# A change to a kernel

A Trainium2 kernel in raw Bass. Each change is traced through the code before it is run; then its result is given, and at the end why.

## The inputs

The reference program's inputs, by name, type and shape:

~~~text
x: float32 [4, 512, 512]
itok_BxS_13_99985: int32 [4, 512]
ctx_2048: float32 [4, 512, 512]
L0_attn_Wq: float32 [512, 512]
L0_attn_Wk: float32 [512, 512]
L0_attn_Wv: float32 [512, 512]
L0_attn_Wo: float32 [512, 512]
L0_ffn_w_gate: float32 [512, 2048]
L0_ffn_w_up: float32 [512, 2048]
L0_ffn_w_down: float32 [2048, 512]
~~~

## The kernel

This version passes the check below. Parts that the changes do not touch are left out, as marked.

~~~python
from contextlib import ExitStack
import concourse.bass as bass
from concourse import mybir
F32 = mybir.dt.float32
F32R = mybir.dt.float32r
BF16 = mybir.dt.bfloat16
F16 = mybir.dt.float16
I32 = mybir.dt.int32
ALU = mybir.AluOpType
ACT = mybir.ActivationFunctionType
AX = mybir.AxisListType
P = 128
# ... lines 13 to 15 left out
def wait_apart(eng, passed, waits):
    for sem, value in waits:
        eng.wait_ge(sem, value)
    eng.sem_inc(passed, 1)
def matmul3(pe, out, a, b, steps, first=0, last=None):
    chain = [(k, i, j) for k in range(steps) for i, j in ((0, 0), (0, 1), (1, 0))]
    last = len(chain) if last is None else last
    for n in range(first, last):
# ... lines 24 to 30 stand in the diff
    HD = D // HEADS
    SLOTS = P // HD
    HPT = P // HD
# ... lines 34 to 37 left out
    RP = 4
    scale = 1.0 / float(T) ** 0.5
    wh, wl = w_split
    with ExitStack() as ctx:
        def sb(name, shape, dt):
            return ctx.enter_context(nc.sbuf_tensor(name, shape, dt))
        def sem(name):
            return ctx.enter_context(nc.semaphore(name))
        x_turned = x_raw[:, :].rearrange("p (k t) -> p k t", k=KT)
        x_res = x_raw[:, :].rearrange("p (r d) -> p r d", r=NB)
        x_hl = [sb("x_hi", [P, KT, T], F32R), sb("x_lo", [P, KT, T], F32R)]
# ... lines 49 to 73 left out
        x1 = [sb(f"x1_{i}", [P, D], F32) for i in range(2)]
# ... lines 75 to 77 left out
        ln = LayerNorm(nc, ctx, "ln1", D)
        bank = [ctx.enter_context(nc.psum_tensor(f"bank{i}", [P, 512], F32)) for i in range(8)]
        S, TP, OB, PJ = bank[0:3], bank[3:5], bank[5:7], bank[7]
        VB, SF, OT, WB = bank[0:4], (bank[3], bank[5], bank[6]), bank[5:7], (bank[4], bank[7])
        SR, TR, OR = len(S), len(TP), len(OB)
# ... lines 83 to 85 left out
        s_xh = sem("s_xh")
        s_xl = sem("s_xl")
# ... lines 88 to 112 left out
        s_ot = sem("s_ot")
        s_oth = sem("s_oth")
        s_otl = sem("s_otl")
# ... lines 116 to 122 stand in the diff
                  8: (38, 2), 9: (45, 2), 10: (52, 2), 11: (59, 3)}
        pieces = {}
        for g, (first, n) in starts.items():
            for i in range(0, 3 * KT, n):
                pieces[first + i // n] = (g, i, i + n)
        split_at = {first + 3 * KT // n: g for g, (first, n) in starts.items()}
# ... lines 129 to 134 left out
        def norm_heads(eng, side, b, m):
            per_batch = (NM - 1, 1)[side]
            n = (b * per_batch + (m if side == 0 else 0)) * 5
            hs = slice(m * HPT, (m + 1) * HPT)
            count = [0]
            def link(ins):
                count[0] += 1
                ins.then_inc(s_t[side], 1)
                eng.wait_ge(s_t[side], n + count[0])
            eng.wait_ge(s_e, b * UPB + (m + 1) * UPM)
            eng.wait_ge(s_c, b * NM + m + 1)
            eng.wait_ge(s_oe, b * NM + m + 1)
# ... lines 147 to 158 left out
            ins = eng.tensor_tensor(o_raw[:, :, hs, :], o_raw[:, :, hs, :],
# ... lines 160 to 162 left out
        PRIMED = 1
        block = ctx.enter_context(nc.Block())
        @block.gpsimd
        def _(pool):
            pool.sem_inc(s_scattered, PRIMED)
            pool.memset(zero[:, :], 0.0).then_inc(s_const, 1)
            pool.memset(mask[:, :], 1.0).then_inc(s_const, 1)
            ln.start(pool)
            route.start(pool)
            pool.memset(ones_bf[:, :], 1.0).then_inc(s_const, 1)
            pool.memset(minus_one[:, :], -1.0).then_inc(s_const, 1)
            for r in range(NB):
                pool.memset(n_up[:, r, :], float((NB - 1 - r) * P)).then_inc(s_const, 1)
            pool.wait_ge(s_const, 4 + NB)
            pool.affine_select(out=mask[:, T - P:T], in_=mask[:, T - P:T], compare_op=ALU.is_ge, fill=0.0,
                               base=0, pattern=[[-1, P]], channel_multiplier=1).then_inc(s_const, 1)
            pool.wait_ge(s_zero, 16)
            pool.wait_ge(route.s_idx_all, 1)
            with pool.Fori(0, B) as b:
                pool.tensor_copy(idx[:, :], idx_all[:, bass.ds(b * NB, NB)]).then_inc(s_idx, 1)
                for m in range(NM - 1):
                    norm_heads(pool, 0, b, m)
                for n in range(NB + 1):
                    if n < NB:
                        ln.rstd(pool, b * NB + n, n)
                    if n > 0:
                        r = n - 1
                        wait_apart(pool, ln.s_passed[1],
                                   [(s_x1, PRIMED + b * NB + r + 1)] + [(s_idx, b + 1)] * (r == 0))
                        pool.indirect_dma_start(sorted_rows, bass.IndirectOffsetOnAxis(idx[:, r:r + 1], 0),
                                                x1[r % 2][:, :], None).then_inc(s_sc[r % 2], 16)
                wait_apart(pool, s_scattered, [(s_sc[i], (b + 1) * (NB // 2) * 16) for i in range(2)])
        NCONST = 5 + NB
        @block.sync
        def _(sp):
# ... lines 198 to 210 left out
            def batch(b, more):
                if more:
                    wait_apart(sp, s_passed_sp, [(s_xl, (b + 1) * KT)])
                    sp.wait_ge(s_z, PRIMED + b * NB)
                    sp.dma_start(x_turned, x_t[b + 1]).then_inc(s_xraw, 16)
                for g in range(G_AHEAD, 2 * NM):
                    stack_up(b, g)
                sp.wait_ge(s_xl, (b + 1 + more) * KT)
                if not more:
                    sp.wait_ge(s_z, PRIMED + b * NB)
                sp.dma_start(x_res, x_rows[b]).then_inc(s_xres, 16)
                if not more:
                    sp.wait_ge(s_pj, B * 2 * NM)
                    for e in range(len(context.raw)):
                        context.load(sp, e)
# ... lines 226 to 236 stand in the diff
            sp.wait_ge(s_const, NCONST)
            tiles = sorted_rows.rearrange("(t p) d -> p t d", p=P)
            zeros = zero[:, :].unsqueeze(1).broadcast_to([P, sorted_rows.shape[0] // P, D])
            sp.dma_start(tiles, zeros).then_inc(s_zero, 16)
# ... lines 241 to 248 stand in the diff
                m, side = g // 2 % NM, g % 2
                if first == 0:
                    pe.wait_ge(s_xl, (b + 1 + g // (2 * NM)) * KT)
                    pe.wait_ge(s_pjl, b * 2 * NM + g)
                ins = matmul3(pe, PJ[:, :], lambda k, i: (wh, wl)[i][side][:, k, m * P:(m + 1) * P],
                              lambda k, j: x_hl[j][:, k, :], KT, first, last)
                if last == 3 * KT:
                    ins.then_inc(s_pj, 1)
# ... lines 257 to 265 left out
            def transposes(b, u):
                _, _, r = units[u]
# ... lines 268 to 270 left out
                for j in range(r + 1):
                    ins = pe.transpose(TP[u % TR][:, j * P:(j + 1) * P], probs[u % RP][:, j * P:(j + 1) * P],
                                       ident[:, :])
                ins.then_inc(s_T, 1)
            def values(b, u):
# ... lines 276 to 283 left out
                for n, (j, half, part) in enumerate(chain):
                    p = (pt_hi, pt_lo)[half][u % RP][:, j * P:(j + 1) * P]
                    ins = pe.matmul(out, p, v3[:, j, part, c:c + HD], start=(n == 0), stop=(n == len(chain) - 1))
# ... lines 287 to 290 left out
            def v_sums(b):
                pe.wait_ge(s_v2, (b + 1) * NB)
                for n in range(NB - 1):
                    for part in range(3):
                        ins = pe.matmul(SF[n][:, :], ones_bf[:, :], v3[:, NB - 1 - n, part, :],
                                        start=(part == 0), stop=(part == 2))
                    ins.then_inc(s_sf, 1)
            def turn_heads(b, r):
# ... lines 299 to 303 left out
                for k in range(KT):
                    ins = pe.transpose(OT[r % 2][:, k * P:(k + 1) * P],
# ... lines 306 to 348 left out
        def _(act):
            def split_proj(b, g):
# ... lines 351 to 353 left out
                act.activation(qk_hl[side][0][:, :], PJ[:, :], ACT.Copy,
                               scale=(scale if side == 0 else 1.0)).then_inc(s_pjh, 1)
# ... lines 356 to 363 left out
            def hi(b, u):
                _, _, r = units[u]
# ... lines 366 to 431 left out
        def _(dve):
# ... lines 433 to 458 left out
            def lo(b, u):
                _, _, r = units[u]
                dve.wait_ge(s_hi, b * UPB + u + 1)
                dve.tensor_tensor(pt_lo[u % RP][:, 0:cols(r)], TP[u % TR][:, 0:cols(r)],
                                  pt_hi[u % RP][:, 0:cols(r)], ALU.subtract).then_inc(s_lo, 1)
# ... lines 464 to 477 left out
            def v_above(b):
                for n in range(NB - 1):
# ... lines 480 to 483 left out
                    else:
                        dve.wait_ge(s_sfe, b * (NB - 1) + n)
                        dve.tensor_tensor(v_tail[:, r, :], SF[n][:, :], v_tail[:, r + 1, :],
                                          ALU.add).then_inc(s_sfe, 1)
# ... lines 488 to 494 left out
            def add_x(b, r):
                dve.wait_ge(s_wo, b * NB + r + 1)
                dve.wait_ge(s_xres, (b + 1) * 16)
                dve.wait_ge(s_x1, PRIMED + b * NB + max(r - 1, 0))
# ... lines 499 to 505 stand in the diff
                    dve.wait_ge(s_sc[r % 2], (b * (NB // 2) + r // 2) * 16)
                ln.scale(dve, z[r % 2], x1[r % 2], b * NB + r, r, s_x1)
            def batch(b, more):
                for u in range(-AHEAD_MAX, UPB - AHEAD_LO):
                    if u + AHEAD_MAX < UPB:
                        maxima(b, u + AHEAD_MAX)
                    if u + AHEAD_LO >= 0:
                        lo(b, u + AHEAD_LO)
# ... lines 514 to 532 left out
                if not more:
                    dve.wait_ge(s_vp, B * NB)
# ... lines 535 to 548 left out
class LayerNorm:
    def __init__(self, nc, ctx, name, D, ring=4):
        self.D = D
        sb = lambda n, shape: ctx.enter_context(nc.sbuf_tensor(f"{name}_{n}", shape, F32))
        self.stats = sb("stats", [P, ring, 6])
        self.mv = sb("mv", [P, ring, 2])
        self.var = sb("var", [P, ring, 1])
        self.r = sb("r", [P, ring, 1])
        self.half = sb("half", [P, 1])
        self.s_half = ctx.enter_context(nc.semaphore(f"{name}_s_half"))
        self.s_passed = [ctx.enter_context(nc.semaphore(f"{name}_s_passed{i}")) for i in range(2)]
        self.s_st = ctx.enter_context(nc.semaphore(f"{name}_s_stats"))
        self.s_mv = ctx.enter_context(nc.semaphore(f"{name}_s_mv"))
        self.s_ve = ctx.enter_context(nc.semaphore(f"{name}_s_ve"))
        self.s_r = ctx.enter_context(nc.semaphore(f"{name}_s_r"))
    def start(self, pool):
        pool.memset(self.half[:, :], -0.5).then_inc(self.s_half, 1)
    def statistics(self, dve, z, s_z, z_count, n, i):
        dve.wait_ge(s_z, z_count)
        dve.bn_stats(self.stats[:, i, :], z[:, :]).then_inc(self.s_st, 1)
        wait_apart(dve, self.s_passed[0], [(self.s_st, n + 1)])
        dve.bn_aggr(self.mv[:, i, :], self.stats[:, i, :]).then_inc(self.s_mv, 1)
    def scale(self, dve, z, out, n, i, s_out):
        dve.wait_ge(self.s_r, n + 1)
        dve.tensor_scalar(out[:, :], z[:, :], self.mv[:, i, 0:1], self.r[:, i, :], ALU.subtract,
                          ALU.mult).then_inc(s_out, 1)
    def rstd(self, pool, n, i):
        wait_apart(pool, self.s_passed[1], [(self.s_mv, n + 1)])
        pool.tensor_scalar(self.var[:, i, :], self.mv[:, i, 1:2], EPS, None, ALU.add).then_inc(self.s_ve, 1)
        pool.wait_ge(self.s_ve, n + 1)
        pool.tensor_tensor(self.r[:, i, :], self.var[:, i, :], self.half[:, :], ALU.pow).then_inc(self.s_r, 1)
class Route:
    def __init__(self, nc, ctx, tok_src, idx_all, tile_expert, N, E, VOCAB):
        NT = N // P
        NS = NT + E - 1
        self.NT, self.NS, self.E, self.per_expert = NT, NS, E, VOCAB // E
        self.tok_src, self.idx_all, self.tile_expert = tok_src, idx_all, tile_expert
        def sb(name, shape, dt=F32):
            return ctx.enter_context(nc.sbuf_tensor(name, shape, dt))
# ... lines 588 to 592 left out
        self.before = sb("before", [P, P], BF16)
# ... lines 594 to 612 left out
    def load(self, sp):
        sp.dma_start(self.tok[:, :], self.tok_src).then_inc(self.s_tok, 16)
    def start(self, pool):
        pool.memset(self.before[:, :], 1.0).then_inc(self.s_c, 1)
        pool.iota(self.tile_i[:, :], [[P, self.NS]], base=0, channel_multiplier=0).then_inc(self.s_c, 1)
        pool.wait_ge(self.s_c, 2)
        pool.affine_select(out=self.before[:, :], in_=self.before[:, :], compare_op=ALU.is_gt, fill=0.0, base=0,
                           pattern=[[1, P]], channel_multiplier=-1).then_inc(self.s_c, 1)
# ... lines 621 to 625 left out
        pe.matmul(tiles, ones, flat, start=True, stop=True).then_inc(self.s_m, 1)
    def chain(self, dve, inside, tiles):
        E, NT = self.E, self.NT
        ge, onehot, run, total, at, at2, base = self.ge, self.onehot, self.run, self.total, self.at, self.at2, self.base
        inside = inside.rearrange("p (e t) -> p e t", e=E)
        tiles = tiles.rearrange("p (e t) -> p e t", e=E)
        count = [0]
        def step(ins):
            count[0] += 1
            ins.then_inc(self.s_v, 1)
            dve.wait_ge(self.s_v, count[0])
# ... lines 637 to 678 left out
def prepare(nc, w_dram, w_split, ident, x_src, x_turned, s_xraw, D):
    KT = D // P
    wh, wl = w_split
    n_w = len(w_dram)
    with ExitStack() as ctx:
        raw = [ctx.enter_context(nc.sbuf_tensor(f"w_raw{i}", [P, KT, D], F32)) for i in range(n_w)]
# ... lines 685 to 687 left out
        block = ctx.enter_context(nc.Block())
        @block.sync
        def _(sp):
            for i in range(n_w):
                sp.dma_start(raw[i][:, :, :], w_dram[i]).then_inc(s_w[i], 16)
            sp.dma_start(x_turned, x_src).then_inc(s_xraw, 16)
        @block.gpsimd
        def _(pool):
            pool.memset(ident[:, :], 0.0).then_inc(s_id, 1)
            pool.wait_ge(s_id, 1)
            pool.affine_select(out=ident[:, :], in_=ident[:, :], compare_op=ALU.not_equal, fill=1.0, base=0,
                               pattern=[[-1, P]], channel_multiplier=1).then_inc(s_id, 1)
        @block.scalar
        def _(act):
            for i in range(n_w):
                act.wait_ge(s_w[i], 16)
                act.activation(wh[i], raw[i][:, :, :], ACT.Copy).then_inc(s_wh, 1)
        @block.vector
        def _(dve):
            for i in range(n_w):
                dve.wait_ge(s_wh, i + 1)
                dve.tensor_tensor(wl[i], raw[i][:, :, :], wh[i].bitcast(F32), ALU.subtract)
class ContextHalves:
    def __init__(self, nc, ctx, src, raw, hi, lo):
        self.src, self.raw, self.hi, self.lo = src, raw, hi, lo
        self.s_in = [ctx.enter_context(nc.semaphore(f"s_ctx{e}")) for e in range(len(raw))]
        self.s_hi = ctx.enter_context(nc.semaphore("s_mh"))
        self.s_lo = ctx.enter_context(nc.semaphore("s_ml"))
    def load(self, sp, e):
        sp.dma_start(self.raw[e], self.src[e]).then_inc(self.s_in[e], 16)
    def cut_hi(self, act, e):
        act.wait_ge(self.s_in[e], 16)
        act.activation(self.hi[:, e], self.raw[e], ACT.Copy).then_inc(self.s_hi, 1)
# ... lines 721 to 730 stand in the diff
    with ExitStack() as ctx:
        def sb(name, shape, dt=F32):
# ... lines 733 to 799 stand in the diff
                if not isinstance(n, int) or n > 1:
                    pe.wait_ge(s_gl, n - 1)
                for k in range(KT):
                    ins = pe.transpose(GB[i][:, k * P:(k + 1) * P], gu[i][:, k * P:(k + 1) * P], ident[:, :])
                ins.then_inc(s_gT, 1)
            def expert_of(n):
                return pe.value_load(tile_expert[0:1, bass.ds(n, 1)], min_val=0, max_val=E - 1)
# ... lines 807 to 813 stand in the diff
                if not isinstance(n, int) or n > 1:
# ... lines 815 to 827 stand in the diff
            tiles(pe, step)
            last(expert_of(NS - 1), NS - 1, 0)
        @block.scalar
        def _(act):
            def x_hi(n, i):
                act.wait_ge(s_xT, n + 1)
                if not isinstance(n, int) or n > 1:
# ... lines 835 to 850 stand in the diff
                act.activation(gt[0][i][:, :, :].rearrange("p k t -> p (k t)"), GB[i][:, :],
                               ACT.Copy).then_inc(s_gh, 1)
# ... lines 853 to 865 stand in the diff
        def _(dve):
            def lo(dst_hl, banks, i, s_in, s_out, n):
                dve.wait_ge(s_in, n + 1)
# ... lines 869 to 889 stand in the diff
    RING = 4
    def __init__(self, nc, ctx, D, J):
        KT = D // P
        self.raw = [ctx.enter_context(nc.sbuf_tensor(f"fw_raw{i}", [P, D], F32)) for i in range(self.RING)]
        self.gate_up = [[ctx.enter_context(nc.sbuf_tensor(f"{n}_{h}", [P, J, KT, P], F32R)) for h in ("hi", "lo")]
                        for n in ("wg", "wu")]
        self.s_raw = [ctx.enter_context(nc.semaphore(f"s_fraw{i}")) for i in range(self.RING)]
# ... lines 897 to 900 left out
    def load(self, sp, n, i, src):
        if not isinstance(n, int) or n >= self.RING:
            sp.wait_ge(self.s_lo, n - self.RING + 1)
        sp.dma_start(self.raw[i % self.RING][:, :], src).then_inc(self.s_raw[i % self.RING], 16)
    def cut_hi(self, act, n, i, dst):
        act.wait_ge(self.s_raw[i % self.RING], (n - i % self.RING) * (16 // self.RING) + 16)
        act.activation(dst, self.raw[i % self.RING][:, :], ACT.Copy).then_inc(self.s_hi, 1)
# ... lines 908 to 914 stand in the diff
    RW = TW // P
    CH = J * P
    NCH = I // CH
    NR = N // TW
# ... lines 919 to 921 left out
    xt = [b[:, 0:KT * N].rearrange("p (k n) -> p k n", k=KT) for b in big]
    with ExitStack() as ctx:
        def sb(name, shape, dt=F32):
            return ctx.enter_context(nc.sbuf_tensor(name, shape, dt))
        def sem(name):
            return ctx.enter_context(nc.semaphore(name))
        wg, wu = weights.gate_up
        wd = [sb(f"wd_{h}", [P, J, D], F32R) for h in ("hi", "lo")]
        sg = [sb(f"fsg{i}", [P, TW]) for i in range(2)]
        h = [sb(f"h{i}", [P, J, TW]) for i in range(2)]
        mag = sb("mag", [P, J, TW])
# ... lines 933 to 941 stand in the diff
        s_g, s_u, s_sg, s_h = sem("s_fg"), sem("s_fu"), sem("s_fsg"), sem("s_fh")
        s_mag, s_ch, s_hh, s_hl = sem("s_mag"), sem("s_ch"), sem("s_hh"), sem("s_hl")
        s_y, s_acc = sem("s_fy"), sem("s_facc")
        s_x3, s_out = sem("s_x3"), sem("s_fout")
# ... lines 946 to 952 stand in the diff
            body(0, True, False)
# ... lines 954 to 965 stand in the diff
        @block.sync
        def _(sp):
            def body(c, first, last):
                for j in range(J):
                    weights.load(sp, PIECES * c + GUP + j, j, down[c][:, j, :])
                if not last:
                    for i in range(GUP):
                        weights.load(sp, PIECES * (c + 1) + i, i, (gate, up)[i % 2][c + 1, i // 2])
            chunks(sp, body)
            for t in range(N // P):
                sp.wait_ge(s_x3, t + 1)
                sp.dma_start(out_rows[t], x2[:, t, :]).then_inc(s_out, 16)
            sp.wait_ge(s_out, N // P * 16)
# ... lines 979 to 1002 stand in the diff
                    ins = pe.transpose(YB[t % RW][:, k * P:(k + 1) * P], x2[:, t, k * P:(k + 1) * P], ident[:, :])
                ins.then_inc(s_xT, 1)
            def inner(c, v):
                r, j = v // J, v % J
                if isinstance(c, int) and c == 0 and j == 0:
                    pe.wait_ge(s_xTl, (r + 1) * RW)
                n = c * NR * J + v
                for m, (w, banks, s_read, s_done) in enumerate(((wg, GB, s_sg, s_g), (wu, UB, s_h, s_u))):
                    if r == 0:
                        pe.wait_ge(s_pl, PIECES * c + 2 * j + m + 1)
                    if not isinstance(n, int) or n >= 2:
                        pe.wait_ge(s_read, n - 1)
                    matmul3(pe, banks[v % 2][:, :], lambda k, i: w[i][:, j, k, :],
                            lambda k, i: xt[i][:, k, r * TW:(r + 1) * TW], KT).then_inc(s_done, 1)
            def outer(c, r, half=None):
                n = c * NR + r
                pe.wait_ge(s_pl, PIECES * c + PIECES)
                pe.wait_ge(s_hl, n + 1 + (half or 0))
                for t in range(RW) if half is None else range(half * RW // 2, (half + 1) * RW // 2):
                    if not isinstance(n, int) or n >= 1:
                        pe.wait_ge(s_acc, RW * (n - 1) + t + 1)
                    matmul3(pe, YB[t][:, :], lambda k, i: hs[i][:, k, t * P:(t + 1) * P],
                            lambda k, i: wd[i][:, k, :], J).then_inc(s_y, 1)
            def body(c, first, last):
                for v in range(NR * J):
                    inner(c, v)
                    if first:
                        if v in turned_at:
                            turn(turned_at[v])
                            turn(turned_at[v] + 1)
                    if v % J == J - 1 and (v > J or not first):
# ... lines 1034 to 1040 left out
        def _(act):
# ... lines 1042 to 1044 left out
            def turned_hi(t):
                act.wait_ge(s_xT, t + 1)
                act.activation(xt[0][:, :, t * P:(t + 1) * P],
                               YB[t % RW][:, :].rearrange("p (k t) -> p k t", k=KT), ACT.Copy).then_inc(s_xTh, 1)
# ... lines 1049 to 1054 left out
            def magnitudes(c, r, half=None):
# ... lines 1056 to 1060 left out
                act.activation(mag[:, :, tw], h[r % 2][:, :, tw], ACT.Abs).then_inc(s_mag, 1)
            def kept_hi(c, r, half=None):
# ... lines 1063 to 1065 left out
                act.wait_ge(s_y, RW * n)
                act.activation(hs[0][:, :, tw], h[r % 2][:, :, tw], ACT.Copy).then_inc(s_hh, 1)
            def body(c, first, last):
                for v in range(NR * J):
                    silu(c, v)
                    if first:
                        if v in turned_at:
                            turned_hi(turned_at[v])
                            turned_hi(turned_at[v] + 1)
                    if v % J == 0 and (v > 0 or not first):
                        kept_hi(*before(c, v, 1))
# ... lines 1077 to 1086 stand in the diff
                    if v > (NR - 1) * J and not last:
                        j = v - (NR - 1) * J - 1
                        for i in (2 * j, 2 * j + 1):
# ... lines 1090 to 1093 left out
            for t in range(RW):
                turned_hi(t)
            chunks(act, body)
            for half in range(2):
                kept_hi(NCH - 1, NR - 1, half)
        @block.vector
# ... lines 1100 to 1116 stand in the diff
                    at = slice(i * P, (i + 1) * P)
                    dve.tensor_tensor(xt[1][:, :, at], YB[i % RW][:, :].rearrange("p (k t) -> p k t", k=KT),
                                      xt[0][:, :, at].bitcast(F32), ALU.subtract).then_inc(s_xTl, 1)
            def product(c, v):
# ... lines 1121 to 1125 left out
                if j == 0 and (not isinstance(rr, int) or rr >= 2):
# ... lines 1127 to 1130 left out
            def compare(c, r, half=None):
                n, tw = c * NR + r + (half or 0), tokens(half)
                dve.wait_ge(s_mag, n + 1)
                for i, at in ((0, 0), (1, 3), (2, 5)):
                    w = J - 1 - i
                    dve.tensor_tensor(beats[:, at:at + w, tw],
                                      mag[:, i:i + 1, tw].broadcast_to([P, w, tw.stop - tw.start]),
                                      mag[:, i + 1:J, tw], ALU.is_ge).then_inc(s_ch, 1)
                dve.wait_ge(s_ch, LINKS * n + 3)
            def choose(c, r, half=None):
# ... lines 1141 to 1153 left out
                for j, (op, least) in enumerate(((ALU.is_ge, 1.5), (ALU.is_ge, 0.5), (ALU.is_le, 0.5),
                                                 (ALU.is_le, 1.5))):
                    ins = dve.scalar_tensor_tensor(out=hr[:, j, tw], in0=wins[:, j, tw], scalar=least,
                                                   in1=hr[:, j, tw], op0=op, op1=ALU.mult)
                    if j > 0:
                        ins.then_inc(s_ch, 1)
            def kept_lo(c, r, half=None):
                n, tw = c * NR + r, tokens(half)
                dve.wait_ge(s_hh, n + 1 + (half or 0))
                dve.wait_ge(s_y, RW * n)
                dve.tensor_tensor(hs[1][:, :, tw], h[r % 2][:, :, tw], hs[0][:, :, tw].bitcast(F32),
                                  ALU.subtract).then_inc(s_hl, 1)
            def add_up(c, r, norm):
                n = c * NR + r
                for t in range(RW):
                    dve.wait_ge(s_y, RW * n + t + 1)
                    rows = x2[:, r * RW + t, :]
                    dve.tensor_tensor(rows, YB[t][:, :], rows, ALU.add).then_inc(s_acc, 1)
                    if norm:
                        statistics(c, r, t)
            def statistics(c, r, t):
                ln.statistics(dve, x2[:, r * RW + t, :], s_acc, RW * (c * NR + r) + t + 1, r * RW + t, t)
            def norm_rows(r):
                for t in range(RW):
                    rows = x2[:, r * RW + t, :]
                    ln.scale(dve, rows, rows, r * RW + t, t, s_x3)
            def body(c, first, last):
                for v in range(NR * J):
                    product(c, v)
# ... lines 1183 to 1190 stand in the diff
                        add_up(*before(c, v, 2), last and v >= 2 * J)
                    if v % J == 2 and v >= 2 * J and last:
                        norm_rows(v // J - 2)
# ... lines 1194 to 1200 stand in the diff
                        j = v - (NR - 1) * J - 1
                        for i in (2 * j, 2 * j + 1):
                            gate_up_piece(c, i)
# ... lines 1204 to 1211 stand in the diff
            last = (NCH - 1, NR - 1)
            compare(*last, 0)
            choose(*last, 0)
# ... lines 1215 to 1219 left out
            for t in range(RW):
# ... lines 1221 to 1224 left out
def build(nc, x, x_t, tok, ctx_t, wq, wk, wv, wo, gate, up, down, out):
    B, T, D = x.shape
    N = B * T
    E = ctx_t.shape[0]
    I = down.shape[0]
    VOCAB = 25000
    KT = D // P
    NB = T // P
    NS = N // P + E - 1
# ... lines 1234 to 1240 stand in the diff
        def sb(name, shape, dt):
            return ctx.enter_context(nc.sbuf_tensor(name, shape, dt))
        def sem(name):
            return ctx.enter_context(nc.semaphore(name))
        ident = sb("ident", [P, P], F32)
        idx_all = sb("idx_all", [P, N // P], I32)
        tile_expert = sb("tile_expert", [P, NS], I32)
        s_xraw = sem("s_xraw")
        big = [sb(f"big_{h}", [P, max(E * KT * D, KT * N)], F32R) for h in ("hi", "lo")]
        with nc.sbuf_tensor("w_qk", [P, 4, KT, D], F32R) as w_qk_tile:
            w_qk = w_qk_tile[:, :, :, :]
        rows_kept = sb("rows_kept", [P, N // P, D], F32)
        hi_lo = [b[:, 0:E * KT * D].rearrange("p (e k n) -> p e k n", e=E, k=KT) for b in (big[1], big[0])]
# ... lines 1254 to 1261 stand in the diff
            w_vo = big[0][:, 0:4 * KT * D].rearrange("p (i k n) -> p i k n", i=4, k=KT)
            w_split = [[w_qk[:, i], w_qk[:, 2 + i], w_vo[:, i], w_vo[:, 2 + i]] for i in range(2)]
            x_t = x_t.rearrange("b (k p) t -> b p k t", p=P)
# ... lines 1265 to 1277 stand in the diff
    import numpy as np
    from concourse import bacc
    from concourse.bass_utils import run_bass_kernel_spmd
# ... lines 1281 to 1305 left out
~~~

## The check

Each version is built for the chip and then run in the instruction-level simulator with its race detector on. The run must end, and the outputs must be finite and agree with the reference within bounds. A version can fail by a data race, a semaphore race, a deadlock, NaN or inf, wrong values, a read of memory that it has not written, or a refusal by the build. The simulator fills memory that was never written with NaN and refuses most reads of bytes that still belong to an earlier tile.

## Change 1, to the kernel above

~~~diff
--- before.py
+++ after.py
@@ -24,7 +24,7 @@
         k, i, j = chain[n]
         ins = pe.matmul(out, a(k, i), b(k, j), start=(n == 0), stop=(n == len(chain) - 1))
     return ins
-def attention(nc, w_split, stacks, ident, idx_all, x_t, x_raw, s_xraw, x_rows, x1_rows,
+def attention(nc, w_split, stacks, ident, idx_all, x_t, x_raw, s_xraw, x_rows,
               sorted_rows, route, context, scratch, B, T, D):
     KT = D // P
     NB = T // P
@@ -116,7 +116,6 @@
         s_wo = sem("s_wo")
         s_z = sem("s_z")
         s_x1 = sem("s_x1")
-        s_x1d = [sem(f"s_x1d{i}") for i in range(2)]
         row_blocks = (2, 3, 1, 0)
         units = [(u // UPM, (u // NB) % HPT, row_blocks[u % NB]) for u in range(UPB)]
         starts = {4: (2, 2), 5: (9, 2), 6: (17, 2), 7: (24, 2),
@@ -226,11 +225,6 @@
                 if more:
                     for g in range(2 * NM, 2 * NM + G_AHEAD):
                         stack_up(b, g)
-                for r in range(NB):
-                    sp.wait_ge(s_x1, PRIMED + b * NB + r + 1)
-                    sp.dma_start(x1_rows[b][:, r, :], x1[r % 2][:, :]).then_inc(s_x1d[r % 2], 16)
-            for i in range(2):
-                sp.sem_inc(s_x1d[i], PRIMED)
             route.load(sp)
             for g in range(G_AHEAD):
                 stack_up(0, g)
@@ -241,8 +235,6 @@
             with sp.Fori(0, B - 1) as b:
                 batch(b, True)
             batch(B - 1, False)
-            for i in range(2):
-                sp.wait_ge(s_x1d[i], PRIMED + B * NB // 2 * 16)
         @block.tensor
         def _(pe):
             def project(b, g, first, last):
@@ -499,7 +491,6 @@
                 dve.tensor_tensor(z[r % 2][:, :], WB[r % 2][:, :], x_res[:, r, :], ALU.add).then_inc(s_z, 1)
                 ln.statistics(dve, z[r % 2], s_z, PRIMED + b * NB + r + 1, b * NB + r, r)
             def norm_rows(b, r):
-                dve.wait_ge(s_x1d[r % 2], PRIMED + (b * (NB // 2) + r // 2) * 16)
                 if r < 2:
                     dve.wait_ge(s_scattered, PRIMED + b)
                 else:
@@ -721,10 +712,11 @@
     def cut_lo(self, dve, e):
         dve.wait_ge(self.s_hi, e + 1)
         dve.tensor_tensor(self.lo[:, e], self.raw[e], self.hi[:, e].bitcast(F32), ALU.subtract).then_inc(self.s_lo, 1)
-def experts(nc, context, ident, tile_expert, sorted_rows, out_rows, weights, ffn_src, x1_in, N, E, D):
+def experts(nc, context, ident, tile_expert, sorted_rows, out_rows, weights, ffn_src, N, E, D):
     KT = D // P
     NS = N // P + E - 1
     RING = weights.RING
+    RR = 4
     m_hl = [context.hi, context.lo]
     src = sorted_rows.rearrange("(t p) d -> t p d", p=P)
     dst = out_rows.rearrange("(t p) d -> t p d", p=P)
@@ -733,67 +725,74 @@
             return ctx.enter_context(nc.sbuf_tensor(name, shape, dt))
         def sem(name):
             return ctx.enter_context(nc.semaphore(name))
-        rows = [sb(f"rows{i}", [P, D]) for i in range(2)]
+        rows = [sb(f"rows{i}", [P, D]) for i in range(RR)]
         xt = [[sb(f"xt_{h}{i}", [P, KT, P], F32R) for i in range(2)] for h in ("hi", "lo")]
         sg = [sb(f"sg{i}", [P, D]) for i in range(2)]
         gu = [sb(f"gu{i}", [P, D]) for i in range(2)]
         gt = [[sb(f"gt_{h}{i}", [P, KT, P], F32R) for i in range(2)] for h in ("hi", "lo")]
+        z = [sb(f"ez{i}", [P, D]) for i in range(2)]
         y = [sb(f"y{i}", [P, D]) for i in range(2)]
+        ln = LayerNorm(nc, ctx, "ln2", D)
         bank = [ctx.enter_context(nc.psum_tensor(f"e_bank{i}", [P, 512], F32)) for i in range(8)]
         XB, UB, GB, YB = bank[0:2], bank[2:4], bank[4:6], bank[6:8]
         s_ml = context.s_lo
-        s_rows = [sem(f"s_rows{i}") for i in range(2)]
+        s_rows = [sem(f"s_rows{i}") for i in range(RR)]
         s_xT, s_xh, s_xl = sem("s_xT"), sem("s_xTh"), sem("s_xTl")
         s_u, s_sg, s_gu = sem("s_u"), sem("s_sg"), sem("s_gu")
         s_gT, s_gh, s_gl = sem("s_gT"), sem("s_gTh"), sem("s_gTl")
-        s_y = sem("s_y")
-        s_ye = [sem(f"s_ye{i}") for i in range(2)]
+        s_y, s_z, s_ye = sem("s_y"), sem("s_ez"), sem("s_ye")
         s_yd = [sem(f"s_yd{i}") for i in range(2)]
         block = ctx.enter_context(nc.Block())
         def tiles(eng, step):
             for n in range(3):
-                step(n, n % 2, min(n, 1))
-            with eng.Fori(1, (NS - 3) // 2) as i:
-                step(2 * i + 1, 1, 1)
-                step(2 * i + 2, 0, 1)
-            for n in range(NS - 2, NS):
-                step(n, n % 2, 1 if n < NS - 1 else 2)
-        assert NS % 2 == 1
+                step(n, n, min(n, 1))
+            with eng.Fori(0, (NS - 7) // 4) as i:
+                for d in range(3, 7):
+                    step(4 * i + d, d % 4, 1)
+            for n in range(NS - 4, NS):
+                step(n, n % 4, 1 if n < NS - 1 else 2)
+        assert NS % 4 == 3
         @block.sync
         def _(sp):
-            def load(n, i):
-                sp.wait_ge(s_xT, n - 1)
-                sp.dma_start(rows[i][:, :], src[n]).then_inc(s_rows[i], 16)
-            def store(n, i):
-                sp.wait_ge(s_ye[i], n - i + 2)
-                sp.dma_start(dst[n], y[i][:, :]).then_inc(s_yd[i], 16)
-            sp.dma_start(rows[0][:, :], src[0]).then_inc(s_rows[0], 16)
-            sp.dma_start(rows[1][:, :], src[1]).then_inc(s_rows[1], 16)
-            load(2, 0)
-            with sp.Fori(0, (NS - 3) // 2) as i:
-                load(2 * i + 3, 1)
-                load(2 * i + 4, 0)
-                store(2 * i, 0)
-                store(2 * i + 1, 1)
-            for i in range(RING):
-                weights.load(sp, i, i, ffn_src[i])
-            sp.wait_ge(s_ml, E)
-            for x1_src, x1_dst, s_in in x1_in:
-                sp.dma_start(x1_dst, x1_src).then_inc(s_in, 16)
-            store(NS - 3, 0)
-            store(NS - 2, 1)
+            def load(n, q):
+                if not isinstance(n, int) or n >= RR:
+                    sp.wait_ge(s_z, n - RR + 1)
+                sp.dma_start(rows[q][:, :], src[n]).then_inc(s_rows[q], 16)
+            def store(n, q):
+                sp.wait_ge(s_ye, n + 1)
+                sp.dma_start(dst[n], y[q % 2][:, :]).then_inc(s_yd[q % 2], 16)
+            def step(n, q, where):
+                if not isinstance(n, int) or n + 3 < NS:
+                    load(n + 3, (q + 3) % 4)
+                if where > 0:
+                    store(n - 1, (q + 3) % 4)
+                if isinstance(n, int) and n == NS - 4:
+                    for i in range(RING):
+                        weights.load(sp, i, i, ffn_src[i])
+            for n in range(3):
+                load(n, n)
+            tiles(sp, step)
             for i in range(RING, 2 * RING):
                 weights.load(sp, i, i, ffn_src[i])
-            store(NS - 1, 0)
+            store(NS - 1, (NS - 1) % 4)
             sp.wait_ge(s_yd[0], (NS + 1) // 2 * 16)
             sp.wait_ge(s_yd[1], NS // 2 * 16)
+        @block.gpsimd
+        def _(pool):
+            def step(n, q, where):
+                if where > 0:
+                    ln.rstd(pool, n - 1, (q + 3) % 4)
+            ln.start(pool)
+            tiles(pool, step)
+            ln.rstd(pool, NS - 1, (NS - 1) % 4)
         @block.tensor
         def _(pe):
-            def x_transposes(n, i):
-                pe.wait_ge(s_rows[i], (n - i) * 8 + 16)
-                pe.wait_ge(s_xl, n - 1 if not isinstance(n, int) or n > 1 else 0)
+            def x_transposes(n, q):
+                pe.wait_ge(s_rows[q], (n - q) * 4 + 16)
+                if not isinstance(n, int) or n > 1:
+                    pe.wait_ge(s_xl, n - 1)
                 for k in range(KT):
-                    ins = pe.transpose(XB[i][:, k * P:(k + 1) * P], rows[i][:, k * P:(k + 1) * P], ident[:, :])
+                    ins = pe.transpose(XB[q % 2][:, k * P:(k + 1) * P], rows[q][:, k * P:(k + 1) * P], ident[:, :])
                 ins.then_inc(s_xT, 1)
             def gu_transposes(n, i):
                 pe.wait_ge(s_gu, n + 1)
@@ -807,7 +806,8 @@
             def times_expert(e, out, a):
                 return matmul3(pe, out[:, :], lambda k, i: a[i][:, k, :],
                                lambda k, j: m_hl[j][:, bass.ds(e, 1), k, :].rearrange("p a n -> p (a n)"), KT)
-            def step(n, i, where):
+            def step(n, q, where):
+                i = q % 2
                 e = expert_of(n)
                 e_last = expert_of(n - 1) if where > 0 else None
                 pe.wait_ge(s_xl, n + 1)
@@ -815,13 +815,14 @@
                     pe.wait_ge(s_gu, n - 1)
                 times_expert(e, UB[i], [xt[h][i] for h in range(2)]).then_inc(s_u, 1)
                 if where < 2:
-                    x_transposes(n + 1, 1 - i)
+                    x_transposes(n + 1, (q + 1) % 4)
                 if where > 0:
                     last(e_last, n - 1, 1 - i)
                 gu_transposes(n, i)
             def last(e, n, i):
                 pe.wait_ge(s_gl, n + 1)
-                pe.wait_ge(s_ye[i], n - i)
+                if not isinstance(n, int) or n > 1:
+                    pe.wait_ge(s_z, n - 1)
                 times_expert(e, YB[i], [gt[h][i] for h in range(2)]).then_inc(s_y, 1)
             x_transposes(0, 0)
             pe.wait_ge(s_ml, E)
@@ -835,16 +836,14 @@
                     act.wait_ge(s_u, n - 1)
                 act.activation(xt[0][i][:, :, :].rearrange("p k t -> p (k t)"), XB[i][:, :],
                                ACT.Copy).then_inc(s_xh, 1)
-            x_hi(0, 0)
-            def step(n, i, where):
+            def step(n, q, where):
+                i = q % 2
                 act.wait_ge(s_u, n + 1)
                 if not isinstance(n, int) or n > 1:
                     act.wait_ge(s_gu, n - 1)
                 act.activation(sg[i][:, :], UB[i][:, :], ACT.Silu).then_inc(s_sg, 1)
                 if where < 2:
                     x_hi(n + 1, 1 - i)
-                if where > 0:
-                    y_out(n - 1, 1 - i)
                 act.wait_ge(s_gT, n + 1)
                 if not isinstance(n, int) or n > 1:
                     act.wait_ge(s_y, n - 1)
@@ -853,13 +852,8 @@
                 if isinstance(n, int) and n == NS - 2:
                     for p in range(RING):
                         weights.cut_hi(act, p, p, weights.place(p, 0))
-            def y_out(n, i):
-                act.wait_ge(s_y, n + 1)
-                if not isinstance(n, int) or n > 1:
-                    act.wait_ge(s_yd[i], (n - i) * 8)
-                act.activation(y[i][:, :], YB[i][:, :], ACT.Copy).then_inc(s_ye[i], 2)
+            x_hi(0, 0)
             tiles(act, step)
-            y_out(NS - 1, 0)
             for p in range(RING, 2 * RING):
                 weights.cut_hi(act, p, p, weights.place(p, 0))
         @block.vector
@@ -869,21 +863,38 @@
                 dve.tensor_tensor(dst_hl[1][i][:, :, :].rearrange("p k t -> p (k t)"), banks[i][:, :],
                                   dst_hl[0][i][:, :, :].rearrange("p k t -> p (k t)").bitcast(F32),
                                   ALU.subtract).then_inc(s_out, 1)
-            for e in range(E // 2, E):
-                context.cut_lo(dve, e)
-            lo(xt, XB, 0, s_xh, s_xl, 0)
-            def step(n, i, where):
+            def add(n, q):
+                dve.wait_ge(s_y, n + 1)
+                if not isinstance(n, int) or n > 1:
+                    dve.wait_ge(s_ye, n - 1)
+                dve.tensor_tensor(z[q % 2][:, :], YB[q % 2][:, :], rows[q][:, :], ALU.add).then_inc(s_z, 1)
+                ln.statistics(dve, z[q % 2], s_z, n + 1, n, q)
+            def norm(n, q):
+                if not isinstance(n, int) or n > 1:
+                    dve.wait_ge(s_yd[q % 2], (n - q % 2) * 8)
+                ln.scale(dve, z[q % 2], y[q % 2], n, q, s_ye)
+            def step(n, q, where):
+                i = q % 2
                 dve.wait_ge(s_sg, n + 1)
                 if not isinstance(n, int) or n > 1:
                     dve.wait_ge(s_gT, n - 1)
                 dve.tensor_tensor(gu[i][:, :], UB[i][:, :], sg[i][:, :], ALU.mult).then_inc(s_gu, 1)
                 if where < 2:
                     lo(xt, XB, 1 - i, s_xh, s_xl, n + 1)
+                if where > 0:
+                    add(n - 1, (q + 3) % 4)
                 lo(gt, GB, i, s_gh, s_gl, n)
+                if where > 0:
+                    norm(n - 1, (q + 3) % 4)
                 if isinstance(n, int) and n == NS - 2:
                     for p in range(RING):
                         weights.cut_lo(dve, p, p, weights.place(p, 1), weights.place(p, 0))
+            for e in range(E // 2, E):
+                context.cut_lo(dve, e)
+            lo(xt, XB, 0, s_xh, s_xl, 0)
             tiles(dve, step)
+            add(NS - 1, (NS - 1) % 4)
+            norm(NS - 1, (NS - 1) % 4)
             for p in range(RING, 2 * RING):
                 weights.cut_lo(dve, p, p, weights.place(p, 1), weights.place(p, 0))
 class FfnWeights:
@@ -908,7 +919,7 @@
     def cut_lo(self, dve, n, i, dst, hi):
         dve.wait_ge(self.s_hi, n + 1)
         dve.tensor_tensor(dst, self.raw[i % self.RING][:, :], hi.bitcast(F32), ALU.subtract).then_inc(self.s_lo, 1)
-def ffn(nc, big, x2, weights, s_x1, ident, idx_all, expert_rows, gate, up, down, out_rows, N, D, I):
+def ffn(nc, big, x2, weights, ident, idx_all, expert_rows, gate, up, down, out_rows, N, D, I):
     KT = D // P
     J = 4
     TW = 512
@@ -933,9 +944,7 @@
         beats = sb("beats", [P, 6, TW], BF16)
         wins = sb("wins", [P, J, TW], BF16)
         hs = [sb(f"hs_{x}", [P, J, TW], F32R) for x in ("hi", "lo")]
-        gathered = [mag, hs[0], hs[1], wd[0]]
         ln = LayerNorm(nc, ctx, "ln3", D)
-        ln2 = LayerNorm(nc, ctx, "ln2", D)
         bank = [ctx.enter_context(nc.psum_tensor(f"f_bank{i}", [P, 512], F32)) for i in range(8)]
         GB, UB, YB = bank[0:2], bank[2:4], bank[4:8]
         s_pl = weights.s_lo
@@ -946,7 +955,6 @@
         s_gat = [sem(f"s_gat{i}") for i in range(RW + NR - 1)]
         def gathered_at(t):
             return (s_gat[t], 16) if t < RW else (s_gat[RW + t // RW - 1], RW * 16)
-        s_z2, s_x2 = sem("s_z2"), sem("s_x2")
         s_xT, s_xTh, s_xTl = sem("s_x2T"), sem("s_x2Th"), sem("s_x2Tl")
         block = ctx.enter_context(nc.Block())
         def chunks(eng, body):
@@ -954,12 +962,9 @@
             with eng.Fori(1, NCH - 1) as c:
                 body(c, False, False)
             body(NCH - 1, False, True)
-        normed_at = {v: RW + 2 * v for v in range(J + 2)}
-        turned_at = {v + 1: t for v, t in normed_at.items()}
+        turned_at = {v + 1: RW + 2 * v for v in range(J + 2)}
         def tokens(half):
             return slice(0, TW) if half is None else slice(half * TW // 2, (half + 1) * TW // 2)
-        def down_at(first):
-            return J + 2 if first else J - 1
         def before(c, v, k):
             r = v // J - k
             return (c, r) if r >= 0 else (c - 1, r + NR)
@@ -979,24 +984,18 @@
         @block.gpsimd
         def _(pool):
             def gather(t):
-                dst = gathered[t // RW][:, t % RW, :]
-                pool.indirect_dma_start(dst if t < RW else dst.bitcast(F32), None, expert_rows,
+                pool.indirect_dma_start(x2[:, t, :], None, expert_rows,
                                         bass.IndirectOffsetOnAxis(idx_all[:, t:t + 1], 0)
                                         ).then_inc(gathered_at(t)[0], 16)
-            ln2.start(pool)
-            ln.start(pool)
             for t in range(N // P):
                 gather(t)
-                if t >= RW:
-                    ln2.rstd(pool, t - RW, t % 4)
-            for t in range(N // P - RW, N // P):
-                ln2.rstd(pool, t, t % 4)
+            ln.start(pool)
             for t in range(N // P):
                 ln.rstd(pool, t, t % 4)
         @block.tensor
         def _(pe):
             def turn(t):
-                pe.wait_ge(s_x2, t + 1)
+                pe.wait_ge(*gathered_at(t))
                 if t >= RW:
                     pe.wait_ge(s_xTl, t - RW + 1)
                 for k in range(KT):
@@ -1077,10 +1076,8 @@
                     if v % J == J - 1:
                         for half in range(2) if last and v == NR * J - 1 else (None,):
                             magnitudes(c, v // J, half)
-                    if v == down_at(first):
-                        if first:
-                            act.wait_ge(s_z2, N // P)
-                        else:
+                    if v == J - 1:
+                        if not first:
                             act.wait_ge(s_y, RW * (c * NR))
                         for j in range(J):
                             weights.cut_hi(act, PIECES * c + GUP + j, j, wd[0][:, j, :])
@@ -1100,17 +1097,6 @@
         def _(dve):
             def gate_up_piece(c, i):
                 weights.cut_lo(dve, PIECES * (c + 1) + i, i, weights.place(i, 1), weights.place(i, 0))
-            def normed(t):
-                r = t // RW
-                for i in (t, t + 1):
-                    dve.wait_ge(s_x1[r], 16)
-                    dve.wait_ge(*gathered_at(i))
-                    g = gathered[r][:, i % RW, :]
-                    dve.tensor_tensor(x2[:, i, :], x2[:, i, :], g if r == 0 else g.bitcast(F32),
-                                      ALU.add).then_inc(s_z2, 1)
-                    ln2.statistics(dve, x2[:, i, :], s_z2, i + 1, i, i % 4)
-                for i in (t, t + 1):
-                    ln2.scale(dve, x2[:, i, :], x2[:, i, :], i, i % 4, s_x2)
             def turned_lo(t):
                 for i in (t, t + 1):
                     dve.wait_ge(s_xTh, i + 1)
@@ -1183,8 +1169,6 @@
                     if first:
                         if v in turned_at:
                             turned_lo(turned_at[v])
-                        if v in normed_at:
-                            normed(normed_at[v])
                     if v % J == 0 and (v > 0 or not first):
                         kept_lo(*before(c, v, 1))
                     if v % J == 1 and (v >= 2 * J or not first):
@@ -1194,7 +1178,7 @@
                     if v % J == J - 1 and not (last and v == NR * J - 1):
                         compare(c, v // J)
                         choose(c, v // J)
-                    if v == down_at(first):
+                    if v == J - 1:
                         for j in range(J):
                             weights.cut_lo(dve, PIECES * c + GUP + j, j, wd[1][:, j, :], wd[0][:, j, :])
                     if v > (NR - 1) * J and not last:
@@ -1204,8 +1188,6 @@
                 if not last:
                     for i in (2 * J - 2, 2 * J - 1):
                         gate_up_piece(c, i)
-            normed(0)
-            normed(2)
             turned_lo(0)
             turned_lo(2)
             chunks(dve, body)
@@ -1234,7 +1216,6 @@
     def scratch(name, shape):
         return nc.dram_tensor(name, shape, F32, kind="Internal").ap()
     qk_dram = [[scratch(f"{n}_{h}_dram", [P, T]) for h in ("hi", "lo")] for n in "qk"]
-    x1_rows = scratch("x1_dram", [B, T, D])
     sorted_rows = scratch("sorted_dram", [NS * P, D])
     expert_rows = scratch("expert_dram", [NS * P, D])
     with ExitStack() as ctx:
@@ -1254,8 +1235,6 @@
         context = ContextHalves(nc, ctx, ctx_t.rearrange("e (k p) n -> e p k n", p=P),
                                 [rows_kept[:, e * KT:(e + 1) * KT, :] for e in range(E)], *hi_lo)
         x2 = rows_kept[:, :, :]
-        s_x1 = [sem(f"s_x1r{b}") for b in range(B)]
-        x1_blocks = x1_rows.rearrange("b (r p) d -> b p r d", p=P)
         with ExitStack() as actx:
             x_raw = actx.enter_context(nc.sbuf_tensor("x_raw", [P, KT * T], F32))
             x_turned = x_raw[:, :].rearrange("p (k t) -> p k t", k=KT)
@@ -1265,13 +1244,12 @@
             prepare(nc, [w.rearrange("(k p) n -> p k n", p=P) for w in (wq, wk, wv, wo)], w_split, ident,
                     x_t[0], x_turned, s_xraw, D)
             attention(nc, w_split, big[1], ident, idx_all, x_t, x_raw, s_xraw,
-                      x.rearrange("b (r p) d -> b p r d", p=P), x1_blocks, sorted_rows,
+                      x.rearrange("b (r p) d -> b p r d", p=P), sorted_rows,
                       Route(nc, actx, tok, idx_all, tile_expert, N, E, VOCAB), context, qk_dram, B, T, D)
         weights = FfnWeights(nc, ctx, D, 4)
         experts(nc, context, ident, tile_expert, sorted_rows, expert_rows, weights,
-                [(gate, up)[i % 2][0, i // 2] for i in range(8)],
-                [(x1_blocks[b], x2[:, b * NB:(b + 1) * NB, :], s_x1[b]) for b in range(B)], N, E, D)
-        ffn(nc, big, x2, weights, s_x1, ident, idx_all, expert_rows, gate, up,
+                [(gate, up)[i % 2][0, i // 2] for i in range(8)], N, E, D)
+        ffn(nc, big, x2, weights, ident, idx_all, expert_rows, gate, up,
             down.rearrange("(c p j) n -> c p j n", p=P, j=4), out.rearrange("b (r p) d -> (b r) p d", p=P), N, D, I)
 def kernel(x, itok_BxS_13_99985, ctx_2048, L0_attn_Wq, L0_attn_Wk, L0_attn_Wv, L0_attn_Wo, L0_ffn_w_gate,
            L0_ffn_w_up, L0_ffn_w_down):
~~~

### Trace

**Step 1. The diff in order.**
- `attention`: loses `x1_rows`, `s_x1d`, its DMAs, prime, final waits, and the `s_x1d` wait in `norm_rows`.
- `experts` header: loses `x1_in`, gains `RR = 4`; `rows` grows to 4; adds `z[2]` and `ln` ("ln2"); `s_rows` has 4, `s_ye` becomes one, `s_z` is new.
- `tiles`: unrolled by 4, passing `q = n % 4`.
- SP `load`/`store`/`step` rewritten; a Pool block is added; PE uses `q` and `s_z`; ACT loses `y_out`; DVE gains `add` and `norm`.
- `ffn`: drops `s_x1`, `gathered`, `ln2`, `s_z2`, `s_x2`, `normed`, `down_at`. Gathers land in `x2`; `turn` waits on `gathered_at`; the `wd` cut moves to `v == J - 1`.
- `build`: arguments and `x1_dram` removed.

**Step 2. Attention: does a removed wait leave `x1` unguarded?** `x1[r % 2]` is still read by the scatter. The writer waits on `s_scattered` for `r < 2` and on `s_sc[r % 2]` otherwise. For r=2, b=0 the latter is 16, the scatter of r=0. The removed DMA was the only other printed reader, so the removed semaphore had nothing left to protect.

**Step 3. Trip counts.** `turned_at` ends at t=15, so N/P=16; `rows_kept` holds E·KT blocks of context, which with KT=4 points to E=4 and NS=19. The assertion 19 % 4 == 3 holds. `tiles` runs 0..2, then Fori of 3 trips: n=3..14, then 15..18. For n=4i+3, q=3; for n=15, 15%4=3. Slots agree. `where` is 0 at n=0 and 2 at n=18.

**Step 4. `rows` ring.** `load(n, q)` waits `s_z >= n - 3`: for n=4, `s_z` 1, so `add(0)` has finished. `add(0)` waited on `s_y`, set by PE matmuls later than the transposes of `rows[0]`, so both readers are done. `x_transposes(n, q)` waits `(n-q)*4+16`: n=4 gives 32, n=18 (q=2) gives 80, the fifth load of slot 2 (2, 6, 10, 14, 18). Loads on a slot do not overlap in flight, so a full 16-step count belongs to one DMA. The ring closes.

**Step 5. YB, `z`, `y`.** `last(n)` for n>1 waits `s_z >= n-1`, meaning `add(n-2)` has read `YB[n%2]`. `add(n)` waits `s_ye >= n-1`, so `norm(n-2)` has read `z`. `norm(n)` waits `s_yd[q%2] >= (n-q%2)*8`: n=2 gives 16, n=3 gives 16, n=18 gives 144, nine even stores 0..16. The final waits, 160 and 144, match 10 and 9 stores.

**Step 6. Could this circle hang?** At trip n=5: DVE runs `gu(5)`, `lo(xt,6)`, `add(4)`, `lo(gt,5)`, `norm(4)`. `add(4)` needs PE `last(4)`, issued after `x_transposes(6)`, which needs load 6. SP issued load 6 in step 3 after `s_z` 3, `add(2)`, DVE step 3. `norm(4)` needs store 2, also SP step 3, which needs `norm(2)` from DVE step 3. Everything points backward. At the tail, SP loads 4..7 wait on `s_lo`, which DVE raises in step 17 before `add(18)`. No cycle.

**Step 7. Layer norm in the experts.** `rstd` reads `half` with no wait on `s_half`. It waits `s_ve` from its own earlier `tensor_scalar`, issued after the memset; all operands stay in their own partitions, and the Trainium skill's stale-read warning for Pool concerns partitions written by a different core. `scale` waits `s_r`; slot reuse four tiles later comes after `s_ye >= n-1`. Operands are legal: `add` has one PSUM input, and Pool touches only SBUF. Padded rows of `sorted_rows` are zeroed, and EPS is added before the power.

**Step 8. Space.** `rows` gains 4 KiB, `z` 4 KiB, plus small `ln` tiles. The printed experts-phase tiles sum to roughly 176 KiB; no pressure is seen.

**Step 9. Gathers into `x2`.** `rows_kept` held the context; its cutters are in earlier blocks. `turn(t)` waits its own gather: 16 for t<4, 64 for the shared semaphores, i.e. all four DMAs. `add_up(0,0)` at v=9 reads `x2` after `s_y`, whose PE matmuls follow the waits for t=0..3. Row 1 comes at v=13, after the turns of 4..7. Closed.

**Step 10. The moved `wd` cut: what did its position order?** YB serves both `turn` (`YB[t % RW]`) and `outer` (`YB[t]`). `turned_at` is {1:4, 2:6, 3:8, 4:10, 5:12, 6:14}. PE reaches `outer` for r=0 at v=7, by `v % J == J - 1 and (v > J or not first)`; the line under that condition is left out, but `outer` is printed whole. For n=0 it waits only `s_pl >= 12` (8 gate/up pieces plus 4 down) and `s_hl >= 1`; `if not isinstance(n, int) or n >= 1` skips `s_acc`.

Before: `down_at(True)` was J+2=6, so DVE raised `s_pl` to 12 at v=6, after `turned_lo(14)` in the same body. That ordered every turn's YB read before `outer`. Now the cut is at v=3, before `turned_lo(10)`, `(12)` and `(14)`.

**Step 11. Does another wait replace it?**
- `s_hl >= 1`: `kept_lo(0,0)` at DVE v=4, after `turned_lo(10)` but before `turned_lo(12)` at v=5.
- `turn(14)`/`turn(15)` wait `s_xTl >= t - RW + 1`, i.e. 11 and 12: tiles up to 11 only.
- `inner(0,7)` waits `s_sg >= 6` and `s_h >= 6`. `product(5)` precedes `turned_lo(12)` in DVE's v=5, and `silu(5)` precedes `turned_hi(12)` in ACT's.
- `inner` waits `s_xTl` only at j=0: 8 at v=4, 12 at v=8, too late.

So nothing makes PE wait for `s_xTl` 13..16. The start=True matmul of `outer(0,0)` into `YB[0]` is unordered against reads of `YB[0]` by `turned_hi(12)` and `turned_lo(12)`; likewise `YB[1..3]` with 13, 14, 15. The Trainium skill's PSUM page states that a TensorE write and a ScalarE or VectorE read of one bank and quadrant must be kept apart by a semaphore.

**Step 12. ACT at v=3.** `cut_hi` into `wd[0]` no longer waits on `s_z2`; `wd` is not a gather target now, so no first-chunk reader remains. For later chunks `s_y` still guards it.

**Step 13. Weighing.** The experts rewrite, its rings and counts close. The moved cut removes the only printed link between the last two turns, 14 and 15, and the first `outer`, on every build. If DVE lags, the values of `xt` lo would also spoil, but the unordered PSUM access comes first. The remaining doubt is the left-out call line under the `v % J` condition. The forecast is a data race on the YB banks in the first chunk of the feed-forward.

Verdict before the run: it fails with a data race (chance of passing: 8 in 100).

### Result

The version failed with a data race.

~~~text
PsumBankConflict: PSUM bank conflict (core 0): PE WRITE(f_bank4) and the earlier Activation READ(f_bank4) both use PSUM bank 4, partitions 0-31, and nothing orders them: the earlier instruction is Activation instruction #738 and engine PE is only synchronized with Activation instructions through #737.
Prior Instruction I-10824 : ACT Activation wait:S[s_x2T]>=13 out=[dt.float32r@big_hi_set+1536:[[8192, 128], [2048, 4], [1, 128]]] in=[dt.float32@f_bank4_set:[[512, 128], [1, 512]], 0, 1, 0] func=ActivationFunctionType.Copy  update:S[s_x2Th]++1
Current Instruction I-8955 :  PE Matmult wait:S[s_hl]>=1 out=[dt.float32@f_bank4_set:[[512, 128], [1, 512]]] in=[dt.float32r@wd_hi_set:[[2048, 128], [1, 512]], dt.float32r@hs_hi_set:[[2048, 128], [1, 128]]] start_tensor_calc=True stop_tensor_calc=False tile_size=(128, 128) tile_position=(0, 0) 
~~~

## Trying a fix

Step 11 found this: `f_bank4` is `YB[0]`, Activation's read waiting `s_x2T` 13 at `big_hi` offset 1536 is `turned_hi(12)`, and PE's write behind `s_hl` 1 is `outer(0, 0)`. That write needs its own wait on `s_xTl`, for all four banks; the early cut can stay.

~~~diff
--- before.py
+++ after.py
@@ -1021,4 +1021,6 @@
                     if not isinstance(n, int) or n >= 1:
                         pe.wait_ge(s_acc, RW * (n - 1) + t + 1)
+                    else:
+                        pe.wait_ge(s_xTl, N // P - RW + t + 1)
                     matmul3(pe, YB[t][:, :], lambda k, i: hs[i][:, k, t * P:(t + 1) * P],
                             lambda k, i: wd[i][:, k, :], J).then_inc(s_y, 1)
~~~

The `else` runs only for n = 0 and waits for 13 to 16, one per bank. `turned_lo(t)` itself waits on `s_xTh`, so each count covers both readers. The last turns are issued at v = 6, and their halves need no `s_y` from `outer`, so likely no circle forms. No space is added. A fault hidden later in the feed-forward remains possible, but most of those lines are unchanged. Chance of passing: 89 in 100.

The patched version passed the check.

The pass confirms that the four waits order both readers of the YB banks before `outer(0, 0)`; it does not settle the chip, on which the patched version was not run. The patch cures the fault. Counts 13 to 16 match tiles 12 to 15, bank by bank, so no bank waits for a later one's reader. The early `wd` cut stays. For n of 1 or more `s_acc` already guards the banks, so no further place needs mending.

## Why change 1 failed

The deciding rule is the one on the Trainium skill's PSUM page: accesses by two engines to one bank and quadrant need a semaphore between them. Before the change the `wd` cut, placed after `turned_lo(14)`, gave that order through `s_pl`. A run on a chip can go wrong: a collision error or corrupted data, or an overwrite of transposed rows not yet read (not run).

The trace in hindsight. The forecast was right by the reported cause. Step 10 decided it, by asking what the old place of the `wd` cut had ordered; step 11 then ruled out the substitutes, and its counts recount correctly. Step 10 rested in part on the left-out line that calls `outer`, and step 13 said so; the message confirms that the first `outer` matmul follows without the needed order. Step 3 inferred N/P = 16 from `turned_at`, and step 8's space sum used the same sizes. The patched version keeps the experts' rings and the gathers as the change wrote them, and its pass supports steps 4 to 9 in the simulator only.

To carry over. When work whose completion raises a semaphore is moved earlier on its engine, list which other work that semaphore had covered by coming after it. For each buffer or PSUM bank that this other work shares with another engine, check that some chain of waits still orders its last access before the next access that conflicts with it.
